# A change to a kernel

A Trainium2 kernel in Tile for eight cores. Each change is traced through the code before it is run; then its result is given, and at the end why.

## The reference

~~~python
import numpy as np
import jax
import jax.numpy as jnp
def _softmax(x, axis=-1):
    return jax.nn.softmax(x, axis=axis)
def _gelu(x):
    return jax.nn.gelu(x, approximate=True)
def _silu(x):
    return jax.nn.silu(x)
def _sigmoid(x):
    return jax.nn.sigmoid(x)
def _layernorm(x, axis=-1, eps=1e-05):
    m = jnp.mean(x, axis=axis, keepdims=True)
    v = jnp.var(x, axis=axis, keepdims=True)
    return (x - m) / jnp.sqrt(v + eps)
def _scatter_add(tgt, idx, src, axis=0):
    return tgt.at[idx].add(src)
def _segment_sum(src, seg, n):
    return jax.ops.segment_sum(src, seg, n)
kernel_name = 'mk_prb_d1_jaxref_r8_40f6f4'
def setup_float32(seed: int=0):
    np.random.seed(seed)
    _w = jnp.asarray
    def _L0_attn_setup():
        import jax, jax.numpy as jnp
        import numpy as np
        import math
        B, S, E = (2, 256, 256)
        H, KVH = (32, 8)
        D = E // H
        THETA, SCALE = (10000.0, 1.0)
        def _rope_cos_sin(seq_len, dim):
            inv_freq = 1.0 / THETA ** (jnp.arange(0, dim, 2, dtype=jnp.float32) / dim)
            t = jnp.arange(seq_len, dtype=jnp.float32) / SCALE
            freqs = jnp.outer(t, inv_freq)
            emb = jnp.concatenate([freqs, freqs], -1)
            return (jnp.cos(emb)[None, :, None, :], jnp.sin(emb)[None, :, None, :])
        def _rotate_half(x):
            d = x.shape[-1] // 2
            return jnp.concatenate([-x[..., d:], x[..., :d]], axis=-1)
        def _apply_rope(x, cos, sin):
            return x * cos + _rotate_half(x) * sin
        key = jax.random.key(0)
        ks = jax.random.split(key, 5)
        sc = 0.02
        return {'x': jax.random.normal(ks[0], (B, S, E), jnp.float32), 'Wq': jax.random.normal(ks[1], (E, E), jnp.float32) * sc, 'Wk': jax.random.normal(ks[2], (KVH * D, E), jnp.float32) * sc, 'Wv': jax.random.normal(ks[3], (KVH * D, E), jnp.float32) * sc, 'Wo': jax.random.normal(ks[4], (E, E), jnp.float32) * sc}
    _L0_attn_in = _L0_attn_setup()
    def _L0_ffn_setup():
        import jax, jax.numpy as jnp
        import numpy as np
        E = 8
        TOP_K = 2
        D = 256
        F = 128
        FS = 256
        B, T = (2, 128)
        key = jax.random.key(0)
        ks = jax.random.split(key, 8)
        s = 0.02
        return {'x': jax.random.normal(ks[0], (B, T, D), dtype=jnp.float32), 'router_w': jax.random.normal(ks[1], (D, E), dtype=jnp.float32) * s, 'shared_gate': jax.random.normal(ks[2], (D, FS), dtype=jnp.float32) * s, 'shared_up': jax.random.normal(ks[3], (D, FS), dtype=jnp.float32) * s, 'shared_down': jax.random.normal(ks[4], (FS, D), dtype=jnp.float32) * s, 'w_gate': jax.random.normal(ks[5], (E, D, F), dtype=jnp.float32) * s, 'w_up': jax.random.normal(ks[6], (E, D, F), dtype=jnp.float32) * s, 'w_down': jax.random.normal(ks[7], (E, F, D), dtype=jnp.float32) * s}
    _L0_ffn_in = _L0_ffn_setup()
    _d = {'L0_attn_x': _L0_attn_in['x'], 'L0_attn_Wq': _L0_attn_in['Wq'], 'L0_attn_Wk': _L0_attn_in['Wk'], 'L0_attn_Wv': _L0_attn_in['Wv'], 'L0_attn_Wo': _L0_attn_in['Wo'], 'L0_ffn_router_w': _L0_ffn_in['router_w'], 'L0_ffn_shared_gate': _L0_ffn_in['shared_gate'], 'L0_ffn_shared_up': _L0_ffn_in['shared_up'], 'L0_ffn_shared_down': _L0_ffn_in['shared_down'], 'L0_ffn_w_gate': _L0_ffn_in['w_gate'], 'L0_ffn_w_up': _L0_ffn_in['w_up'], 'L0_ffn_w_down': _L0_ffn_in['w_down']}
    _x0 = _d['L0_attn_x']
    _d['L0_attn_x'] = jax.random.normal(jax.random.fold_in(jax.random.key(0), 1), (2, 1024, 256), dtype=_x0.dtype)
    del _x0
    return _d
def reference_float32(L0_attn_x, L0_attn_Wq, L0_attn_Wk, L0_attn_Wv, L0_attn_Wo, L0_ffn_router_w, L0_ffn_shared_gate, L0_ffn_shared_up, L0_ffn_shared_down, L0_ffn_w_gate, L0_ffn_w_up, L0_ffn_w_down):
    def _L0_attn_ref(x, Wq, Wk, Wv, Wo):
        import jax, jax.numpy as jnp
        import numpy as np
        import math
        B, S, E = (2, 256, 256)
        H, KVH = (32, 8)
        D = E // H
        THETA, SCALE = (10000.0, 1.0)
        def _rope_cos_sin(seq_len, dim):
            inv_freq = 1.0 / THETA ** (jnp.arange(0, dim, 2, dtype=jnp.float32) / dim)
            t = jnp.arange(seq_len, dtype=jnp.float32) / SCALE
            freqs = jnp.outer(t, inv_freq)
            emb = jnp.concatenate([freqs, freqs], -1)
            return (jnp.cos(emb)[None, :, None, :], jnp.sin(emb)[None, :, None, :])
        def _rotate_half(x):
            d = x.shape[-1] // 2
            return jnp.concatenate([-x[..., d:], x[..., :d]], axis=-1)
        def _apply_rope(x, cos, sin):
            return x * cos + _rotate_half(x) * sin
        b, s, _ = x.shape
        Q = (x @ Wq.T).reshape(b, s, H, D)
        K = (x @ Wk.T).reshape(b, s, KVH, D)
        V = (x @ Wv.T).reshape(b, s, KVH, D)
        cos, sin = _rope_cos_sin(s, D)
        Q = _apply_rope(Q, cos, sin)
        K = _apply_rope(K, cos, sin)
        rep = H // KVH
        K = jnp.repeat(K, rep, axis=2)
        V = jnp.repeat(V, rep, axis=2)
        scores = jnp.einsum('bqhd,bkhd->bhqk', Q, K) / math.sqrt(D)
        probs = jax.nn.softmax(scores, axis=-1)
        out = jnp.einsum('bhqk,bkhd->bqhd', probs, V).reshape(b, s, H * D)
        return out @ Wo.T
    def _L0_ffn_ref(x, router_w, shared_gate, shared_up, shared_down, w_gate, w_up, w_down):
        import jax, jax.numpy as jnp
        import numpy as np
        E = 8
        TOP_K = 2
        D = 256
        F = 128
        FS = 256
        B, T = (2, 128)
        Bx, Tx, Dx = x.shape
        N = Bx * Tx
        xf = x.reshape(N, Dx)
        shared = jax.nn.silu(xf @ shared_gate) * (xf @ shared_up) @ shared_down
        probs = jax.nn.softmax(xf @ router_w, axis=-1)
        topk_vals, topk_ids = jax.lax.top_k(probs, TOP_K)
        combine = jnp.zeros((N, E), dtype=xf.dtype).at[jnp.arange(N)[:, None], topk_ids].add(topk_vals)
        gated = jax.nn.silu(jnp.einsum('nd,edf->enf', xf, w_gate))
        up = jnp.einsum('nd,edf->enf', xf, w_up)
        y = jnp.einsum('enf,efd->end', gated * up, w_down)
        routed = jnp.einsum('ne,end->nd', combine, y)
        return (shared + routed).reshape(Bx, Tx, Dx)
    x = L0_attn_x
    xn = _layernorm(x, axis=-1)
    x = x + _L0_attn_ref(xn, L0_attn_Wq, L0_attn_Wk, L0_attn_Wv, L0_attn_Wo) + _L0_ffn_ref(xn, L0_ffn_router_w, L0_ffn_shared_gate, L0_ffn_shared_up, L0_ffn_shared_down, L0_ffn_w_gate, L0_ffn_w_up, L0_ffn_w_down)
    return x
_drawn_inputs = setup_float32
def setup_float32(seed=0):
    import zlib
    import numpy as np
    out = dict(_drawn_inputs(seed))
    spreads = {}
    factors = {'L0_attn_Wq': 8.0,
     'L0_attn_Wk': 8.0,
     'L0_attn_Wv': 8.0,
     'L0_attn_Wo': 8.0,
     'L0_ffn_router_w': 8.0,
     'L0_ffn_shared_gate': 3.371,
     'L0_ffn_shared_up': 3.324,
     'L0_ffn_shared_down': 3.324,
     'L0_ffn_w_gate': 8.0,
     'L0_ffn_w_up': 8.0,
     'L0_ffn_w_down': 8.0}
    for name, (base, spread) in spreads.items():
        noise = np.random.default_rng([zlib.crc32(name.encode()), seed]).standard_normal(out[name].shape)
        drawn = base * np.exp(spread * noise) if base else spread * noise
        out[name] = jnp.asarray(drawn.astype(out[name].dtype))
    for name, factor in factors.items():
        out[name] = (out[name] * factor).astype(out[name].dtype)
    return out
def setup_inputs():
    return {k: jnp.asarray(v).astype(jnp.bfloat16) for k, v in setup_float32(0).items()}
def reference(**inputs):
    out = reference_float32(**{k: v.astype(jnp.float32) for k, v in inputs.items()})
    return jax.tree.map(lambda v: v.astype(jnp.bfloat16), out)
~~~

## The kernel

This version passes the check below.

~~~python
import math
from contextlib import ExitStack
import numpy as np
import concourse.bass as bass
from concourse import mybir
BF = mybir.dt.bfloat16
F32 = mybir.dt.float32
I16 = mybir.dt.int16
I32 = mybir.dt.int32
ACT = mybir.ActivationFunctionType
ALU = mybir.AluOpType
AX = mybir.AxisListType
SCALE = 1.0 / math.sqrt(8.0)
EPS = 1e-5
SHIFT2 = 3.2 * 3.2 / 8.0
NB = 2
SB = 3
VW = 72
MW = 64 + VW
ALL = [list(range(8))]
COMPACT = (0, 1, 2, 4, 6, 8, 11, 13, 15)
def input_shard_spec():
    return {"L0_attn_x": ("core_a", ("core_b", "hbm"), None)}
def rope_table():
    inv = 1.0 / 10000.0 ** (np.arange(0, 8, 2, dtype=np.float32) / 8)
    fr = np.outer(np.arange(1024, dtype=np.float32), inv).astype(np.float32)
    emb = np.concatenate([fr, fr], -1).astype(np.float64)
    sin = np.sin(emb)
    sin[:, 0:4] *= -1.0
    t = np.concatenate([np.cos(emb), sin], -1).astype(np.float32)
    return np.ascontiguousarray(t.reshape(8, 128, 16).transpose(1, 0, 2).reshape(128, 128))
def kernel(tc, ins, outs):
    nc = tc.nc
    out = outs[0]
    x = ins["L0_attn_x"]
    tab = nc.inline_tensor(rope_table(), name="rope_tab")
    quarter = nc.sync.partition_id() % 4
    with (
        tc.sbuf_pool(name="cst", bufs=1) as cp,
        tc.sbuf_pool(name="wrk", bufs=2) as wp,
        ExitStack() as pools,
        ExitStack() as stack,
    ):
        first = ExitStack()
        pp = first.enter_context(tc.psum_pool(name="pp", bufs=7))
        pz = first.enter_context(tc.psum_pool(name="pz", bufs=1))
        stack.enter_context(tc.manual_schedule())
        wkv = cp.tile([128, 2, 128], BF, name="wkv")
        wq = cp.tile([128, 2, 256], BF, name="wq")
        nc.scalar.dma_start(out=wq[:], in_=ins["L0_attn_Wq"].rearrange("(c p) f -> p c f", p=128))
        nc.scalar.dma_start(out=wkv[:, 0, :], in_=ins["L0_attn_Wk"].rearrange("o (c f) -> (o c) f", c=2))
        nc.scalar.preload_act_table_set("exp_and_others")
        xk = cp.tile([128, 2, 256], BF, name="xk")
        nc.sync.dma_start(out=xk[:], in_=x[0].rearrange("(t p) f -> p t f", p=128))
        cs = cp.tile([128, 2, 16], F32, name="cs")
        nc.sync.dma_start(out=cs[:].rearrange("p t f -> p (t f)"), in_=tab[:, bass.ds(quarter * 32, 32)])
        nc.sync.dma_start(out=wkv[:, 1, :], in_=ins["L0_attn_Wv"].rearrange("o (c f) -> (o c) f", c=2))
        wo = cp.tile([128, 2, 256], BF, name="wo")
        rw = cp.tile([128, 2, 8], BF, name="rw")
        wg = cp.tile([128, 8, 2, 128], BF, name="wg")
        wu = cp.tile([128, 8, 2, 128], BF, name="wu")
        wd = cp.tile([128, 8, 256], BF, name="wd")
        sg = cp.tile([128, 2, 256], BF, name="sg")
        su = cp.tile([128, 2, 256], BF, name="su")
        sd = cp.tile([128, 2, 256], BF, name="sd")
        for w, src in (
            (rw, ins["L0_ffn_router_w"].rearrange("(c p) e -> p c e", p=128)),
            (wo, ins["L0_attn_Wo"].rearrange("(c p) f -> p c f", p=128)),
            (sg, ins["L0_ffn_shared_gate"].rearrange("(p c) f -> p c f", c=2)),
            (su, ins["L0_ffn_shared_up"].rearrange("(p c) f -> p c f", c=2)),
            (wg, ins["L0_ffn_w_gate"].rearrange("e (p c) f -> p e c f", c=2)),
            (wu, ins["L0_ffn_w_up"].rearrange("e (p c) f -> p e c f", c=2)),
        ):
            nc.sync.dma_start(out=w[:], in_=src)
        idb = cp.tile([128, 128], BF, name="idb")
        nc.gpsimd.memset(idb[:], 0.0)
        nc.gpsimd.affine_select(
            out=idb[:], in_=idb[:], compare_op=ALU.not_equal, fill=1.0, base=0, pattern=[[-1, 128]], channel_multiplier=1
        )
        wz = cp.tile([128, 512], BF, name="wz")
        nc.vector.memset(wz[:], 0.0)
        ones = cp.tile([128, 128], BF, name="ones")
        nc.vector.memset(ones[:], 1.0)
        power = cp.tile([128, 1], F32, name="power")
        nc.vector.memset(power[:], -0.5)
        Kp = cp.tile([128, 8, 2, 4, 32], BF, name="Kp")
        Qp = cp.tile([128, 2, 4, 2, 4, 32], BF, name="Qp")
        Va = cp.tile([128, 8 * VW + 32], BF, name="Va")
        Vv = Va[:, 0 : 8 * VW].rearrange("p (k v) -> p k v", v=VW)
        msg = cp.tile([128, 2, MW], BF, name="msg")
        gath = cp.tile([128, 8, 2, MW], BF, name="gath")
        nc.vector.memset(Kp[:].rearrange("p a b c d -> p (a b c d)"), 0.0)
        nc.vector.memset(Qp[:, 0].rearrange("p b c d e -> p (b c d e)"), 0.0)
        nc.vector.memset(Kp[:, :, :, :, 8:9].rearrange("p a b c d -> p (a b c) d"), -1.0)
        nc.gpsimd.memset(msg[:].rearrange("p k v -> p (k v)"), 1.0)
        nc.gpsimd.memset(Va[:, 8 * VW :], 0.0)
        fin = [cp.tile([128, 256], BF, name=f"fin{t}") for t in range(2)]
        flags = cp.tile([1, 16], BF, name="flags")
        nc.gpsimd.memset(flags[:], 0.0)
        WT = cp.tile([128, 2, 384], BF, name="WT")
        wj = cp.tile([128, 128], F32, name="wj")
        wsq = cp.tile([128, 1], F32, name="wsq")
        bm = cp.tile([128, 8], F32, name="bm")
        bmw = cp.tile([128, 8], BF, name="bmw")
        kss = cp.tile([128, 2, 8], F32, name="kss")
        stats = cp.tile([128, 2, 6], F32, name="stats")
        mv = cp.tile([128, 2, 2], F32, name="mv")
        rstd = cp.tile([128, 2, 1], F32, name="rstd")
        csr = cp.tile([128, 2, 16], F32, name="csr")
        xc = cp.tile([128, 2, 256], BF, name="xc")
        xT = cp.tile([128, 2, 2, 128], BF, name="xT")
        KT = cp.tile([128, 8, 2, 128], BF, name="KT")
        QC = cp.tile([128, 512], BF, name="QC")
        QT = [[cp.tile([128, 4, 512], BF, name=f"QT{t}{h}") for h in range(2)] for t in range(2)]
        nc.gpsimd.memset(QT[0][0][:].rearrange("p g f -> p (g f)"), 0.0)
        def warm(w, n, cols=512):
            for _ in range(n):
                nc.tensor.matmul(w[:, 0:cols], lhsT=wz[:, 0:128], rhs=wz[:, 0:cols], start=True, stop=True)
        def rope(eng, dsts, src, c, tmp):
            shape = list(src.shape)
            cc = c[:, :, 0:8].unsqueeze(2).broadcast_to(shape)
            lo = c[:, :, 8:12].unsqueeze(2).broadcast_to(shape[:3] + [4])
            hi = c[:, :, 12:16].unsqueeze(2).broadcast_to(shape[:3] + [4])
            eng.tensor_tensor(tmp[0], src, cc, ALU.mult)
            eng.tensor_tensor(tmp[1][:, :, :, 0:4], src[:, :, :, 4:8], lo, ALU.mult)
            eng.tensor_tensor(tmp[1][:, :, :, 4:8], src[:, :, :, 0:4], hi, ALU.mult)
            for d in dsts:
                eng.tensor_tensor(d, tmp[0], tmp[1], ALU.add)
        ownk = cp.tile([128, 2, 64], F32, name="ownk")
        ownq = cp.tile([128, 3, 128], F32, name="ownq")
        def own_project(po, t, c0, c1):
            for ic in range(2):
                nc.tensor.matmul(po, lhsT=xT[:, t, ic, :], rhs=WT[:, ic, c0:c1], start=ic == 0, stop=ic == 1)
        def k_slots(k0, n):
            return Kp[:, k0 : k0 + n].rearrange("p k h g s -> p k (h g) s")[:, :, :, 0:8]
        def k_rope(eng, t):
            tk = wp.tile([128, 2, 1, 8, 8], F32, name="tk")
            m = msg[:, t : t + 1, 0:64].rearrange("p k (j d) -> p k j d", d=8)
            rope(eng, [k_slots(t, 1), m], ownk[:, t : t + 1, :].rearrange("p k (j d) -> p k j d", d=8), csr[:, t : t + 1, :], [tk[:, 0], tk[:, 1]])
        def k_transpose(pt, k0, n):
            for k in range(n):
                for h in range(2):
                    nc.tensor.transpose(pt[:, k, h, :], Kp[:, k0 + k, h].rearrange("p g s -> p (g s)"), idb[:])
        def k_trans(k0, n=2):
            pt = pm.tile([128, n, 2, 128], BF, name="ptk", tag="m")
            k_transpose(pt, k0, n)
            nc.vector.tensor_copy(KT[:, k0 : k0 + n].rearrange("p k h t -> p (k h t)"), pt[:].rearrange("p k h t -> p (k h t)"))
        poq = {}
        def q_src(t, h):
            return poq[t, h] if (t, h) in poq else ownq[:, 2 * t + h - 1, :]
        def q_project():
            pt = pm.tile([128, 3, 128], F32, name="pq3", tag="m")
            for n in range(3):
                t, h = divmod(n + 1, 2)
                own_project(pt[:, n, :], t, 256 * h, 256 * h + 128)
            nc.vector.tensor_copy(ownq[:], pt[:])
        def fill(n):
            warm(pm.tile([128, 512], F32, name="fill", tag="m"), n)
        def wq1_prep():
            pt = pm.tile([128, 256], BF, name="pw1", tag="m")
            wq_transpose(1, pt, 0)
            wq_copy(nc.vector.tensor_copy, 1, pt, 0)
        def q_dst(t, h):
            return Qp[:, t, :, h].rearrange("p r g s -> p g r s")
        def q_shift(t, h, sq=None):
            if sq is None:
                sq = wp.tile([128, 16, 8], F32, name="sq")
                s3 = q_src(t, h).rearrange("p (h d) -> p h d", d=8)
                nc.vector.tensor_tensor(sq[:], s3, s3, ALU.mult)
            q2 = wp.tile([128, 16], F32, name="q2")
            nc.vector.tensor_reduce(q2[:], sq[:], AX.X, ALU.add)
            pr = wp.tile([128, 4, 4], BF, name="pr")
            nc.vector.tensor_tensor(
                pr[:], q2[:].rearrange("p (j r) -> p j r", r=4), kss[:, t, h * 4 : h * 4 + 4].unsqueeze(2).broadcast_to([128, 4, 4]), ALU.mult
            )
            nc.vector.tensor_scalar(q_dst(t, h)[:, :, :, 8].bitcast(I16), pr[:].bitcast(I16), 0.5, float(0x1FBD), ALU.mult, ALU.add)
        def q_rope(t, h):
            tq = wp.tile([128, 2, 4, 4, 8], F32, name="tq")
            c = csr[:, t : t + 1, :].broadcast_to([128, 4, 16])
            rope(nc.vector, [q_dst(t, h)[:, :, :, 0:8]], q_src(t, h).rearrange("p (j r d) -> p j r d", r=4, d=8), c, [tq[:, 0], tq[:, 1]])
        def q_trans(t, h):
            pt = pm.tile([128, 4, 128], BF, name="ptq", tag="m")
            for r in range(4):
                nc.tensor.transpose(pt[:, r, :], Qp[:, t, r, h].rearrange("p g s -> p (g s)"), idb[:])
            q = wp.tile([128, 4, 128], BF, name="qall")
            nc.vector.tensor_copy(q[:], pt[:])
            for g in range(4):
                gs = slice(32 * g, 32 * g + 32)
                nc.sync.dma_start(out=QT[t][h][gs, g, :], in_=q[gs].rearrange("p r q -> p (r q)"))
        zt = pz.tile([128, 512], F32, name="zt")
        def bank(name, dtype=F32):
            return pp.tile([128, 512 if dtype == F32 else 1024], dtype, name=name, tag="b")
        def wq_copy(eng, oc, pt, o):
            eng(WT[:, :, oc * 256 : oc * 256 + 128], pt[:, o : o + 256].rearrange("p (c o) -> p c o", c=2))
        def wkv_copy(eng, n, pt):
            eng(WT[:, :, 128 + n * 64 : 192 + n * 64], pt[:, 0:128].rearrange("p (o c) -> p c o", c=2))
        def wq_transpose(oc, pt, o):
            for ic in range(2):
                nc.tensor.transpose(pt[:, o + ic * 128 : o + ic * 128 + 128], wq[:, oc, ic * 128 : ic * 128 + 128], idb[:])
        def center(t):
            nc.vector.bn_stats(stats[:, t, :], xk[:, t])
            nc.vector.bn_aggr(mv[:, t, :], stats[:, t, :])
            nc.vector.tensor_scalar(xc[:, t, :], xk[:, t, :], mv[:, t, 0:1], None, ALU.subtract)
        def x_transpose(t, pt):
            for ic in range(2):
                nc.tensor.transpose(pt[:, ic * 128 : ic * 128 + 128], xc[:, t, ic * 128 : ic * 128 + 128], idb[:])
            nc.scalar.copy(xT[:, t].rearrange("p a b -> p (a b)"), pt[:, 0:256])
        def scales(t):
            nc.gpsimd.tensor_scalar(rstd[:, t], mv[:, t, 1:2], EPS, None, ALU.add)
            nc.gpsimd.tensor_tensor(rstd[:, t], rstd[:, t], power[:, 0:1], ALU.pow)
            nc.gpsimd.tensor_scalar(csr[:, t], cs[:, t], rstd[:, t], None, ALU.mult)
        exchange = ExitStack()
        cc = exchange.enter_context(tc.collective(replica_groups=ALL, shared_outs=[gath[:]], sems=1))
        (recv,) = cc.sems
        pwk, pwq = bank("pwk", BF), bank("pwq", BF)
        px = [bank("px0", BF), bank("px1", BF)]
        poq0 = bank("poq0")
        pok = [bank("pok0"), bank("pok1")]
        poq[0, 0] = poq0[:, 0:128]
        warm(zt, 6)
        nc.tensor.transpose(pwk[:, 0:128], wkv[:, 0, :], idb[:])
        wkv_copy(nc.scalar.copy, 0, pwk)
        wq_transpose(0, pwq, 0)
        wq_copy(nc.scalar.copy, 0, pwq, 0)
        nc.vector.tensor_reduce(bm[:], idb[:].rearrange("p (g d) -> p g d", d=16), AX.X, ALU.add)
        center(0)
        scales(0)
        x_transpose(0, px[0])
        center(1)
        scales(1)
        nc.vector.tensor_tensor(wj[:], wkv[:, 0, :], wkv[:, 0, :], ALU.mult)
        nc.vector.tensor_reduce(wsq[:], wj[:], AX.X, ALU.add)
        nc.vector.tensor_scalar(bmw[:], bm[:], wsq[:], SHIFT2, ALU.mult, ALU.mult)
        warm(zt, 1)
        own_project(pok[0][:, 0:192], 0, 0, 192)
        own_project(poq[0, 0], 0, 0, 128)
        nc.scalar.copy(ownk[:, 0], pok[0][:, 128:192])
        sq0 = wp.tile([128, 16, 8], F32, name="sq")
        nc.scalar.activation(sq0[:].rearrange("p h d -> p (h d)"), pok[0][:, 0:128], ACT.Square)
        pws, pwv = bank("pws"), bank("pwv", BF)
        x_transpose(1, px[1])
        nc.tensor.matmul(pws[:, 0:8], lhsT=ones[:], rhs=bmw[:], start=True, stop=True)
        nc.tensor.transpose(pwv[:, 0:128], wkv[:, 1, :], idb[:])
        wkv_copy(nc.scalar.copy, 1, pwv)
        own_project(pok[1][:, 0:64], 1, 128, 192)
        nc.scalar.copy(ownk[:, 1], pok[1][:, 0:64])
        for t in range(2):
            nc.vector.tensor_scalar(kss[:, t, :], pws[:, 0:8], rstd[:, t], rstd[:, t], ALU.mult, ALU.mult)
        q_shift(0, 0, sq0)
        k_rope(nc.gpsimd, 0)
        q_rope(0, 0)
        k_rope(nc.vector, 1)
        pov = bank("pov")
        for t in range(2):
            own_project(pov[:, t * 64 : t * 64 + 64], t, 192, 256)
            v = msg[:, t, 64:MW].rearrange("p (j s) -> p j s", s=9)[:, :, 0:8]
            nc.scalar.activation(v, pov[:, t * 64 : t * 64 + 64].rearrange("p (j d) -> p j d", d=8), ACT.Copy, scale=rstd[:, t, :])
        pk0, pq = bank("pk0", BF), [bank("pqa", BF), bank("pqb", BF)]
        for h in range(2):
            nc.tensor.transpose(pk0[:, h * 128 : h * 128 + 128], Kp[:, 0, h].rearrange("p g s -> p (g s)"), idb[:])
        nc.scalar.copy(KT[:, 0].rearrange("p h t -> p (h t)"), pk0[:, 0:256])
        warm(zt, 2)
        for r in range(4):
            nc.tensor.transpose(pq[r // 2][:, r % 2 * 128 : r % 2 * 128 + 128], Qp[:, 0, r, 0].rearrange("p g s -> p (g s)"), idb[:])
        warm(zt, 1)
        nc.vector.tensor_copy(QC[:, 0:256], pq[0][:, 0:256])
        nc.scalar.copy(QC[:, 256:512], pq[1][:, 0:256])
        for g in range(4):
            gs = slice(32 * g, 32 * g + 32)
            nc.sync.dma_start(out=QT[0][0][gs, g, :], in_=QC[gs])
        nc.sync.dma_start(out=wd[:], in_=ins["L0_ffn_w_down"].rearrange("e p f -> p e f"))
        nc.sync.dma_start(out=sd[:], in_=ins["L0_ffn_shared_down"].rearrange("(c p) f -> p c f", p=128))
        del poq[0, 0]
        first.close()
        psc = pools.enter_context(tc.psum_pool(name="psc", bufs=SB, reuse_waits="tile"))
        pacc = pools.enter_context(tc.psum_pool(name="pacc", bufs=1, reuse_waits="tile"))
        pm = pools.enter_context(tc.psum_pool(name="pm", bufs=1, reuse_waits="tile"))
        inc = cc.remote_dma_broadcast_einops(
            gath[:].rearrange("p r k f -> p r (k f)"), msg[:].rearrange("p k f -> p (k f)"), remote_sem=recv, repeat="R p f -> S p R f"
        )
        cc.wait_inc(recv, inc, acquire=[gath[:]])
        exchange.close()
        nc.gpsimd.tensor_copy(Vv[:, 0:2], msg[:, :, 64:MW])
        others = {}
        for eng in (nc.gpsimd, nc.vector):
            p = eng.partition_id()
            others[eng] = [(p // 4) * 4 + (p + i) % 4 for i in range(1, 4)]
        wop = cp.tile([128, 2, 2, 128], BF, name="wop")
        def wo_split():
            for oc in range(2):
                nc.gpsimd.tensor_copy(wop[:, oc].rearrange("o e (k d) -> o k e d", d=8), wo[:, oc, :].rearrange("o (k e d) -> o k e d", e=2, d=8))
        def clear():
            nc.gpsimd.memset(Qp[:, 1].rearrange("p b c d e -> p (b c d e)"), 0.0)
            for h in range(2):
                nc.gpsimd.memset(QT[1][h][:].rearrange("p g f -> p (g f)"), 0.0)
        nc.gpsimd.memset(QT[0][1][:].rearrange("p g f -> p (g f)"), 0.0)
        def unpack_k():
            for i, s in enumerate(others[nc.vector]):
                k0 = 2 + 2 * i
                src = gath[:, bass.ds(s, 1), :, 0:64].rearrange("p o k (j d) -> p (o k) j d", d=8)
                nc.vector.tensor_copy(k_slots(k0, 2), src)
        def unpack_v():
            for i, s in enumerate(others[nc.gpsimd]):
                k0 = 2 + 2 * i
                nc.gpsimd.tensor_copy(Vv[:, k0 : k0 + 2], gath[:, bass.ds(s, 1), :, 64:MW].rearrange("p o k f -> p (o k) f"))
        wsr = cp.tile([128, 8], F32, name="wsr")
        res = cp.tile([128, 2, 256], F32, name="res")
        xn = cp.tile([128, 2, 256], BF, name="xn")
        xnT = cp.tile([128, 2, 256], BF, name="xnT")
        comb = cp.tile([128, 2, 8], BF, name="comb")
        cb = cp.tile([128, 8, 256], BF, name="cb")
        cdram = nc.dram_tensor("comb_rows", [8, 256], BF)
        hT = cp.tile([128, 10, 256], BF, name="hT")
        WoT = cp.tile([128, 2, 256], BF, name="WoT")
        WoP = cp.tile([128, 2, 256], BF, name="WoP")
        negm = cp.tile([128, 2, 1], F32, name="negm")
        xeT = cp.tile([128, 2, 2, 128], BF, name="xeT")
        def norm():
            for t in range(2):
                nc.gpsimd.tensor_scalar(xn[:, t, :], xk[:, t, :], mv[:, t, 0:1], rstd[:, t, :], ALU.subtract, ALU.mult)
        def ffn_prep():
            pt = pm.tile([128, 2, 2, 128], BF, name="ptx", tag="m")
            for ic in range(2):
                for t in range(2):
                    nc.tensor.transpose(pt[:, ic, t, :], xn[:, t].rearrange("p (f c) -> p c f", c=2)[:, ic, :], idb[:])
            nc.vector.tensor_copy(xnT[:].rearrange("p a b -> p (a b)"), pt[:].rearrange("p a b c -> p (a b c)"))
        def router_prep():
            nc.vector.tensor_scalar(negm[:], mv[:, :, 0:1], -1.0, None, ALU.mult)
            pt = pm.tile([128, 2, 2, 128], BF, name="ptx", tag="m")
            for t in range(2):
                for ic in range(2):
                    nc.tensor.transpose(pt[:, t, ic, :], xk[:, t, ic * 128 : ic * 128 + 128], idb[:])
            nc.vector.tensor_copy(xeT[:], pt[:])
        def router():
            pr = pm.tile([128, 3, 8], F32, name="prt", tag="m")
            for ic in range(2):
                nc.tensor.matmul(pr[:, 2, :], lhsT=ones[:], rhs=rw[:, ic, :], start=ic == 0, stop=ic == 1)
            for t in range(2):
                for ic in range(2):
                    nc.tensor.matmul(pr[:, t, :], lhsT=xeT[:, t, ic, :], rhs=rw[:, ic, :], start=ic == 0, stop=ic == 1)
            nc.vector.tensor_copy(wsr[:], pr[:, 2, :])
            lg = wp.tile([128, 2, 8], F32, name="lg")
            for t in range(2):
                nc.vector.scalar_tensor_tensor(lg[:, t], wsr[:], negm[:, t, :], pr[:, t, :], ALU.mult, ALU.add)
            nc.vector.tensor_tensor(lg[:], lg[:], rstd[:].broadcast_to([128, 2, 8]), ALU.mult)
            m8 = wp.tile([128, 2, 8], F32, name="m8")
            for t in range(2):
                nc.vector.max(m8[:, t], lg[:, t])
            dl = wp.tile([128, 2, 8], F32, name="dl")
            nc.vector.tensor_tensor(dl[:], lg[:], m8[:, :, 0:1].broadcast_to([128, 2, 8]), ALU.subtract)
            mk = wp.tile([128, 2, 8], F32, name="mk")
            for t in range(2):
                nc.vector.tensor_scalar(mk[:, t], lg[:, t], m8[:, t, 1:2], 0.5, ALU.is_ge, ALU.mult)
            return dl, mk
        routed = []
        def router_exp():
            dl, mk = routed.pop()
            pe = wp.tile([128, 2, 8], F32, name="pe")
            nc.scalar.activation(pe[:], dl[:], ACT.Exp)
            routed.append((pe, mk))
        def router_b():
            pe, mk = routed.pop()
            sm = wp.tile([128, 2], F32, name="sm")
            nc.vector.tensor_reduce(sm[:], pe[:], AX.X, ALU.add)
            rs = wp.tile([128, 2], F32, name="rs")
            nc.vector.reciprocal(rs[:], sm[:])
            for t in range(2):
                nc.vector.scalar_tensor_tensor(comb[:, t, :], pe[:, t], rs[:, t : t + 1], mk[:, t], ALU.mult, ALU.mult)
        def spread():
            for t in range(2):
                nc.sync.dma_start(out=cdram[:, t * 128 : t * 128 + 128].rearrange("e p -> p e"), in_=comb[:, t, :])
            nc.sync.dma_start(out=cb[:], in_=cdram[:, :].unsqueeze(0).broadcast_to([128, 8, 256]))
        def ffn_block(b):
            pg = pm.tile([128, 2, 256], F32, name="pg", tag="m")
            for n, (w, s) in enumerate(((wg, sg), (wu, su))):
                for ic in range(2):
                    l = w[:, b, ic, :] if b < 8 else s[:, ic, (b - 8) * 128 : (b - 8) * 128 + 128]
                    nc.tensor.matmul(pg[:, n, :], lhsT=l, rhs=xnT[:, ic, :], start=ic == 0, stop=ic == 1)
            th = wp.tile([128, 256], F32, name="th")
            nc.scalar.activation(th[:], pg[:, 0, :], ACT.Tanh, scale=0.5)
            a = wp.tile([128, 256], F32, name="ag")
            nc.vector.scalar_tensor_tensor(a[:], th[:], 1.0, pg[:, 0, :], ALU.add, ALU.mult)
            if b >= 8:
                nc.vector.scalar_tensor_tensor(hT[:, b, :], a[:], 0.5, pg[:, 1, :], ALU.mult, ALU.mult)
                return
            h = wp.tile([128, 256], F32, name="hh")
            nc.vector.tensor_tensor(h[:], a[:], pg[:, 1, :], ALU.mult)
            nc.gpsimd.tensor_tensor(hT[:, b, :], h[:], cb[:, b, :], ALU.mult)
        downs = {}
        def ffn_down(t, b0, b1):
            if b0 == 0:
                downs[t] = pm.tile([128, 256], F32, name="py", tag="m")
            py = downs[t]
            for i in range(b0, b1):
                b = (i + 8) % 10
                w = wd[:, b, :] if b < 8 else sd[:, b - 8, :]
                nc.tensor.matmul(py[:], lhsT=hT[:, b, t * 128 : t * 128 + 128], rhs=w, start=i == 0, stop=i == 9)
            if b1 == 10:
                nc.vector.tensor_tensor(res[:, t, :], py[:], xk[:, t, :], ALU.add)
        def wo_prep():
            pt = pm.tile([128, 2, 2, 128], BF, name="ptw", tag="m")
            for fc in range(2):
                for oc in range(2):
                    nc.tensor.transpose(pt[:, fc, oc, :], wo[:, oc, fc * 128 : fc * 128 + 128], idb[:])
            nc.vector.tensor_copy(WoT[:].rearrange("p a b -> p (a b)"), pt[:].rearrange("p a b c -> p (a b c)"))
        def wo_prep_split():
            pt = pm.tile([128, 2, 2, 128], BF, name="ptv", tag="m")
            for e in range(2):
                for oc in range(2):
                    nc.tensor.transpose(pt[:, e, oc, :], wop[:, oc, e, :], idb[:])
            nc.vector.tensor_copy(WoP[:].rearrange("p a b -> p (a b)"), pt[:].rearrange("p a b c -> p (a b c)"))
        units = [(0, 0, None), (0, 1, None), (1, None, 0), (1, None, 1)]
        aT = cp.tile([128, 2, 2, 128], BF, name="aT")
        good = cp.tile([128, 4, 16], BF, name="good")
        state = {}
        def misc(shape, dtype, name, last):
            if not last:
                return pm.tile(shape, dtype, name=name, tag="m")
            n = int(np.prod(shape[1:]))
            full = psc.tile([128, NB * 512 * (2 if dtype == BF else 1)], dtype, name=name, tag="sc")
            v = full[0 : shape[0], 0:n]
            return v.rearrange("p (a b c) -> p a b c", b=shape[2], c=shape[3]) if len(shape) == 4 else v
        def finish_a(u, acc):
            ab = wp.tile([128, 4, 128], BF, name="ab")
            f = acc[:].rearrange("p (r q) -> p r q", r=4)
            for r in range(0, 4, 2):
                nc.vector.tensor_copy(ab[:, r : r + 2], f[:, r : r + 2])
            state[u] = ab
        def finish_b(u, check, last=False):
            ab = state[u]
            pt = misc([128, 4, 4, 32], BF, "pta", last)
            for r in range(4):
                nc.tensor.transpose(pt[:, r].rearrange("p g s -> p (g s)"), ab[:, r, :], idb[:])
            rd = wp.tile([128, 4, 4], F32, name="rd")
            nc.vector.reciprocal(rd[:], pt[:, :, :, 8])
            at = wp.tile([128, 4, 4, 8], BF, name="at")
            if units[u][2] is None:
                nc.vector.tensor_tensor(
                    at[:].rearrange("p g r d -> p r g d"), pt[:, :, :, 0:8], rd[:].unsqueeze(3).broadcast_to([128, 4, 4, 8]), ALU.mult
                )
            else:
                av = at[:].rearrange("p a b d -> p (a b) d").rearrange("p (h g j) d -> p h j g d", h=2, g=4)
                for h in range(2):
                    nc.vector.tensor_tensor(
                        av[:, h],
                        pt[:, 2 * h : 2 * h + 2, :, 0:8],
                        rd[:, 2 * h : 2 * h + 2].unsqueeze(3).broadcast_to([128, 2, 4, 8]),
                        ALU.mult,
                    )
            state[u] = at
            if check:
                clamped = wp.tile([128, 4, 4], F32, name="clamped")
                nc.vector.tensor_scalar(clamped[:], pt[:, :, :, 8], 1e-30, 1e30, ALU.max, ALU.min)
                nc.vector.tensor_tensor(good[:, u, :].rearrange("p (r g) -> p r g", g=4), clamped[:], pt[:, :, :, 8], ALU.is_equal)
        def finish_c(u, last=False):
            t, h, part = units[u]
            p2 = misc([128, 128], BF, "pta2", last)
            nc.tensor.transpose(p2[:], state.pop(u)[:].rearrange("p g r d -> p (g r d)"), idb[:])
            nc.vector.tensor_copy(aT[:, t, h if part is None else part, :], p2[:])
        def flag():
            pf = misc([128, 64], F32, "pf", True)
            nc.tensor.matmul(pf[:], lhsT=ones[:], rhs=good[:].rearrange("p a b -> p (a b)"), start=True, stop=True)
            gm = wp.tile([128, 1], F32, name="gm")
            nc.vector.tensor_reduce(gm[:], pf[:], AX.X, ALU.min)
            nc.vector.tensor_scalar(flags[:, 0:1], gm[0:1], 127.5, None, ALU.is_lt)
        def project(u, last):
            t, h, part = units[u]
            po = misc([128, 256], F32, "pop", last)
            if part is None:
                for h in range(2):
                    nc.tensor.matmul(po[:], lhsT=aT[:, t, h, :], rhs=WoT[:, h, :], start=h == 0, stop=h == 1)
                rows = slice(0, 128)
            else:
                rows = slice(64 * part, 64 * part + 64)
                for e in range(2):
                    nc.tensor.matmul(
                        po[rows], lhsT=aT[:, t, part, 64 * e : 64 * e + 64], rhs=WoP[:, e, :], start=e == 0, stop=e == 1, tile_position=(0, 64 * part)
                    )
            nc.vector.tensor_tensor(fin[t][rows, 0:256], po[rows], res[rows, t, :], ALU.add)
        sending = {}
        def ready(u):
            t, h, part = units[u]
            rows = slice(0, 128) if part is None else slice(64 * part, 64 * part + 64)
            block = ExitStack()
            shared = [every[t][rows]] + ([votes[:]] if u == 3 else [])
            cc = block.enter_context(tc.collective(replica_groups=ALL, shared_outs=shared, sems=len(shared)))
            sending[u] = block, cc, rows
        def send(u):
            t = units[u][0]
            block, cc, rows = sending.pop(u)
            recv = cc.sems[0]
            if u == 3:
                voted = cc.remote_dma_broadcast_einops(votes[:], flags[:], remote_sem=cc.sems[1], repeat="R p f -> S p R f")
            inc = cc.remote_dma_broadcast_einops(every[t][rows], fin[t][rows], remote_sem=recv, repeat="R p f -> S p R f")
            cc.wait_inc(recv, inc, acquire=[every[t][rows]])
            if u == 3:
                cc.wait_inc(cc.sems[1], voted, acquire=[votes[:]])
            block.close()
            o = out[:, :, :].flatten().rearrange("(r t p f) -> t p r f", t=2, p=128, f=256)[t][rows]
            nc.sync.dma_start(out=o, in_=every[t][rows])
        def attention(extra, compact):
            acc = {}
            pbuf = {}
            def chunk(m, i, hooks):
                u, kt = divmod(m, 8)
                t, h, part = units[u]
                s = psc.tile([128, NB, 512], F32, name="s", tag="sc")
                if part is None:
                    for n in range(2):
                        g = 2 * i + n
                        gs = slice(32 * g, 32 * g + 32) if m in compact else slice(0, 128)
                        q = QC[gs] if m in compact and u == 0 else QT[t][h][gs, g, :]
                        nc.tensor.matmul(s[:, n, :], lhsT=KT[gs, kt, h, :], rhs=q, start=True, stop=True)
                else:
                    for g in range(4):
                        q = QT[t][i][:, g, :].rearrange("p (r q) -> p r q", r=4)[:, :, 64 * part : 64 * part + 64]
                        nc.tensor.matmul(s[:, g // 2, g % 2 * 256 : g % 2 * 256 + 256], lhsT=KT[:, kt, i, :], rhs=q, start=True, stop=True)
                for f in hooks:
                    f()
                p = wp.tile([128, NB, 512], BF, name="pexp", bufs=6)
                nc.scalar.activation(p[:].rearrange("p a b -> p (a b)"), s[:].rearrange("p a b -> p (a b)"), ACT.Exp, scale=SCALE)
                pbuf[m, i] = p
            def pv(m):
                u, kt = divmod(m, 8)
                t, h, part = units[u]
                if kt == 0:
                    acc[u] = pacc.tile([128, 512], F32, name="acc", tag="acc")
                last = 0 if part is None else 1
                for i in range(last + 1):
                    if m == 31 and i:
                        warm(misc([128, 512], F32, "w31", True), 2)
                    for g in range(4):
                        c = kt * VW + (4 * (h if part is None else i) + g) * 9
                        if part is None:
                            o, p = acc[u][32 * g : 32 * g + 32, :], pbuf[m, g // 2][:, g % 2, :]
                        else:
                            o = acc[u][32 * g : 32 * g + 32, 256 * i : 256 * i + 256]
                            p = pbuf[m, i][:, g // 2, g % 2 * 256 : g % 2 * 256 + 256]
                        nc.tensor.matmul(o, lhsT=Va[:, c : c + 32], rhs=p, start=kt == 0 and i == 0, stop=kt == 7 and i == last, tile_position=(0, 32 * g))
                if kt == 7:
                    finish_a(u, acc.pop(u))
            for m in range(32):
                for i, pos in enumerate("ab"):
                    chunk(m, i, extra.get((m, pos + "0"), ()))
                    for f in extra.get((m, pos), ()):
                        f()
                if m:
                    pv(m - 1)
            pv(31)
            warm(misc([128, 512], F32, "wend", True), 2)
        every = [cp.tile([128, 8, 256], BF, name=f"every{t}") for t in range(2)]
        votes = cp.tile([1, 8, 16], BF, name="votes")
        extra = {}
        def add(m, pos, *fs):
            extra.setdefault((m, pos), []).extend(fs)
        def each(f, *args):
            return [lambda a=a: f(*a) for a in args]
        k_trans(1, 1)
        add(0, "b", *each(fill, (1,)))
        add(1, "a", *each(fill, (3,)))
        add(1, "b", unpack_k, unpack_v, norm, clear, wo_split, *each(k_trans, (2,)))
        add(2, "a", *each(k_trans, (4,)))
        add(2, "b", *each(k_trans, (6,)))
        add(3, "a", wq1_prep)
        add(3, "b", q_project)
        add(4, "a", *each(q_shift, (0, 1)))
        add(4, "b", *each(q_rope, (0, 1)))
        add(5, "a", router_prep)
        add(5, "b", *each(q_trans, (0, 1)))
        add(6, "a", ffn_prep)
        add(6, "b", lambda: routed.append(router()))
        add(7, "a", router_exp, *each(q_shift, (1, 0)))
        add(7, "b", router_b, spread, *each(q_rope, (1, 0)))
        add(8, "b", *each(q_shift, (1, 1)))
        add(9, "b", *each(q_rope, (1, 1)))
        add(10, "a", *each(finish_b, (0, True)))
        add(10, "b", *each(q_trans, (1, 0)))
        add(12, "a", *each(finish_c, (0,)))
        add(12, "b", *each(q_trans, (1, 1)))
        add(18, "b", wo_prep)
        add(20, "b", wo_prep_split)
        add(18, "a", *each(finish_b, (1, True)))
        add(20, "a", *each(finish_c, (1,)))
        blocks = (8, 9, 11, 13, 14, 15, 16, 17, 19, 21)
        for i, m in enumerate(blocks):
            add(m, "a0", *each(ffn_block, ((i + 8) % 10,)))
        for t in range(2):
            for i in range(5):
                n = 45 + 5 * t + i
                add(n // 2, "ab"[n % 2], *each(ffn_down, (t, 2 * i, 2 * i + 2)))
        add(25, "b", *each(ready, (1,)))
        add(27, "b", *each(project, (1, False)), *each(send, (1,)))
        add(28, "a", *each(finish_b, (2, True)), *each(ready, (2,)))
        add(28, "b", *each(finish_c, (2,)))
        add(29, "a", *each(project, (2, False)))
        add(29, "b", *each(send, (2,)))
        add(31, "a", *each(ready, (3,)))
        attention(extra, COMPACT)
        finish_b(3, True, True)
        finish_c(3, True)
        flag()
        project(3, True)
        send(3)
        stack.close()
        bad = cp.tile([1, 1], I32, name="bad")
        nc.vector.tensor_reduce(bad[:], votes[:, :, 0:1], AX.XY, ALU.max)
        redo = nc.values_load(bad[0:1, 0:1], min_val=0, max_val=1)
        with tc.If(redo > 0, preferred_fallthrough_block=False):
            for t in range(2):
                for h in range(2):
                    for g in range(4):
                        for r in range(4):
                            s = psc.tile([128, NB, 512], F32, name="smax", tag="sc")
                            for n in range(2):
                                nc.tensor.matmul(
                                    s[:, n, :],
                                    lhsT=QT[t][h][32 * g : 32 * g + 8, g, r * 128 : r * 128 + 128],
                                    rhs=KT[32 * g : 32 * g + 8, 4 * n : 4 * n + 4, h, :],
                                    start=True,
                                    stop=True,
                                )
                            nc.vector.tensor_reduce(Qp[:, t, r, h, g, 8:9], s[:, 0:2].rearrange("p a b -> p (a b)"), AX.X, ALU.max)
                for h in range(2):
                    q_trans(t, h)
            redo_extra = {}
            for u in range(3):
                redo_extra[8 * u + 9, "b"] = [lambda u=u: (finish_b(u, False), finish_c(u))]
            attention(redo_extra, ())
            finish_b(3, False)
            finish_c(3)
            for u in range(1, 4):
                project(u, False)
                ready(u)
                send(u)
~~~

## The check

Each version is built for the chip and then run in the instruction-level simulator with its race detector on. The run must end, and the outputs must be finite and agree with the reference within bounds. A version can fail by a data race, a semaphore race, a deadlock, NaN or inf, wrong values, a read of memory that it has not written, or a refusal by the build. The simulator fills memory that was never written with NaN and refuses most reads of bytes that still belong to an earlier tile. Tile gives a tile its slot at its first write; tiles of one tag take their slots in the order in which the code first writes them, while other ready work may be reordered; a deadlock over slots is found when the kernel is built. The race detector takes semaphore waits and drains, with what follows from them, as order. Queue order serves between TensorE's matmuls and transposes, except in the row-tile case below; on another engine it does not order a compute instruction's write after an earlier compute instruction's read, whatever the distance. It also counts as data races, when nothing orders them, two engines on one PSUM bank and 32-partition quadrant, reads included; two matmuls from different row tiles of one tiling mode into one bank and quadrant; and two Pool instructions in which different Q7 cores both read or both write the same 16 partitions, the cores being counted from each operand's start partition. A wait on an engine's compute instruction covers its earlier compute instructions. Most reads of SBUF or PSUM bytes last written under another tensor's name are refused, padding included.

## Change 1, to the kernel above

~~~diff
--- before.py
+++ after.py
@@ -386,17 +386,13 @@
             h = wp.tile([128, 256], F32, name="hh")
             nc.vector.tensor_tensor(h[:], a[:], pg[:, 1, :], ALU.mult)
             nc.gpsimd.tensor_tensor(hT[:, b, :], h[:], cb[:, b, :], ALU.mult)
-        downs = {}
         def ffn_down(t, b0, b1):
-            if b0 == 0:
-                downs[t] = pm.tile([128, 256], F32, name="py", tag="m")
-            py = downs[t]
+            py = pm.tile([128, 256], F32, name="py", tag="m")
             for i in range(b0, b1):
                 b = (i + 8) % 10
                 w = wd[:, b, :] if b < 8 else sd[:, b - 8, :]
-                nc.tensor.matmul(py[:], lhsT=hT[:, b, t * 128 : t * 128 + 128], rhs=w, start=i == 0, stop=i == 9)
-            if b1 == 10:
-                nc.vector.tensor_tensor(res[:, t, :], py[:], xk[:, t, :], ALU.add)
+                nc.tensor.matmul(py[:], lhsT=hT[:, b, t * 128 : t * 128 + 128], rhs=w, start=i == b0, stop=i == b1 - 1)
+            nc.vector.tensor_tensor(res[:, t, :], py[:], res[:, t, :] if b0 else xk[:, t, :], ALU.add)
         def wo_prep():
             pt = pm.tile([128, 2, 2, 128], BF, name="ptw", tag="m")
             for fc in range(2):
@@ -431,8 +427,10 @@
             pt = misc([128, 4, 4, 32], BF, "pta", last)
             for r in range(4):
                 nc.tensor.transpose(pt[:, r].rearrange("p g s -> p (g s)"), ab[:, r, :], idb[:])
+            clamped = wp.tile([128, 4, 4], F32, name="clamped")
+            nc.vector.tensor_scalar(clamped[:], pt[:, :, :, 8], 1e-30, 1e30, ALU.max, ALU.min)
             rd = wp.tile([128, 4, 4], F32, name="rd")
-            nc.vector.reciprocal(rd[:], pt[:, :, :, 8])
+            nc.vector.reciprocal(rd[:], clamped[:])
             at = wp.tile([128, 4, 4, 8], BF, name="at")
             if units[u][2] is None:
                 nc.vector.tensor_tensor(
@@ -449,8 +447,6 @@
                     )
             state[u] = at
             if check:
-                clamped = wp.tile([128, 4, 4], F32, name="clamped")
-                nc.vector.tensor_scalar(clamped[:], pt[:, :, :, 8], 1e-30, 1e30, ALU.max, ALU.min)
                 nc.vector.tensor_tensor(good[:, u, :].rearrange("p (r g) -> p r g", g=4), clamped[:], pt[:, :, :, 8], ALU.is_equal)
         def finish_c(u, last=False):
             t, h, part = units[u]
@@ -517,7 +513,7 @@
                         nc.tensor.matmul(s[:, g // 2, g % 2 * 256 : g % 2 * 256 + 256], lhsT=KT[:, kt, i, :], rhs=q, start=True, stop=True)
                 for f in hooks:
                     f()
-                p = wp.tile([128, NB, 512], BF, name="pexp", bufs=6)
+                p = wp.tile([128, NB, 512], BF, name="pexp", bufs=8)
                 nc.scalar.activation(p[:].rearrange("p a b -> p (a b)"), s[:].rearrange("p a b -> p (a b)"), ACT.Exp, scale=SCALE)
                 pbuf[m, i] = p
             def pv(m):
@@ -542,10 +538,11 @@
             for m in range(32):
                 for i, pos in enumerate("ab"):
                     chunk(m, i, extra.get((m, pos + "0"), ()))
+                    if m > 1 and i == 0:
+                        pv(m - 2)
                     for f in extra.get((m, pos), ()):
                         f()
-                if m:
-                    pv(m - 1)
+            pv(30)
             pv(31)
             warm(misc([128, 512], F32, "wend", True), 2)
         every = [cp.tile([128, 8, 256], BF, name=f"every{t}") for t in range(2)]
@@ -564,36 +561,33 @@
         add(3, "a", wq1_prep)
         add(3, "b", q_project)
         add(4, "a", *each(q_shift, (0, 1)))
-        add(4, "b", *each(q_rope, (0, 1)))
-        add(5, "a", router_prep)
-        add(5, "b", *each(q_trans, (0, 1)))
-        add(6, "a", ffn_prep)
+        add(4, "b", ffn_prep, *each(q_rope, (0, 1)))
+        add(5, "a", *each(q_trans, (0, 1)))
+        add(6, "a", router_prep)
         add(6, "b", lambda: routed.append(router()))
         add(7, "a", router_exp, *each(q_shift, (1, 0)))
-        add(7, "b", router_b, spread, *each(q_rope, (1, 0)))
+        add(7, "b", router_b, spread)
+        add(8, "a", *each(q_rope, (1, 0)))
         add(8, "b", *each(q_shift, (1, 1)))
-        add(9, "b", *each(q_rope, (1, 1)))
         add(10, "a", *each(finish_b, (0, True)))
-        add(10, "b", *each(q_trans, (1, 0)))
+        add(10, "b", *each(q_rope, (1, 1)))
         add(12, "a", *each(finish_c, (0,)))
+        add(11, "a", *each(q_trans, (1, 0)))
         add(12, "b", *each(q_trans, (1, 1)))
-        add(18, "b", wo_prep)
-        add(20, "b", wo_prep_split)
-        add(18, "a", *each(finish_b, (1, True)))
+        for t in range(2):
+            add(14, "ab"[t], *each(ffn_down, (t, 0, 4)))
+            add(25, "ab"[t], *each(ffn_down, (t, 4, 10)))
+        add(16, "a", wo_prep)
+        add(18, "a", wo_prep_split)
+        add(18, "b", *each(finish_b, (1, True)))
         add(20, "a", *each(finish_c, (1,)))
-        blocks = (8, 9, 11, 13, 14, 15, 16, 17, 19, 21)
-        for i, m in enumerate(blocks):
-            add(m, "a0", *each(ffn_block, ((i + 8) % 10,)))
-        for t in range(2):
-            for i in range(5):
-                n = 45 + 5 * t + i
-                add(n // 2, "ab"[n % 2], *each(ffn_down, (t, 2 * i, 2 * i + 2)))
+        for i in range(10):
+            add(5 + 2 * i, "b0", *each(ffn_block, ((i + 8) % 10,)))
         add(25, "b", *each(ready, (1,)))
-        add(27, "b", *each(project, (1, False)), *each(send, (1,)))
-        add(28, "a", *each(finish_b, (2, True)), *each(ready, (2,)))
-        add(28, "b", *each(finish_c, (2,)))
-        add(29, "a", *each(project, (2, False)))
-        add(29, "b", *each(send, (2,)))
+        add(26, "a", *each(project, (1, False)), *each(send, (1,)))
+        add(26, "b", *each(finish_b, (2, True)), *each(ready, (2,)))
+        add(27, "b", *each(finish_c, (2,)))
+        add(28, "a", *each(project, (2, False)), *each(send, (2,)))
         add(31, "a", *each(ready, (3,)))
         attention(extra, COMPACT)
         finish_b(3, True, True)
~~~

### Trace

1. The diff, hunk by hunk.
 - `ffn_down`: takes a fresh `py` (tag "m", one bank) per call; `start`/`stop` per call; `res[:, t, :]` becomes an in-place sum.
 - `finish_b`: `clamped` is always made and feeds the reciprocal; the old pair of lines goes.
 - `pexp`: bufs 6 to 8.
 - `attention`: `pv(m - 2)` after chunk a, instead of `pv(m - 1)` after chunk b; `pv(30)` is added at the end.
 - Schedule: `ffn_prep`, `router_prep`, `q_rope`, `q_trans`, `wo_prep`, `finish_*`, `ffn_block`, `ffn_down`, `project`, `ready` and `send` move.

2. `ffn_down` arithmetic. Calls are (t,0,4) at m=14 and (t,4,10) at m=25. The first runs i=0..3, b=8,9,0,1, with start at i=0 and stop at i=3. The second runs i=4..9, b=2..7, with start at i=4 and stop at i=9. All ten blocks appear once. The first adds `xk`; the second has `b0`=4, so it adds `res[:, t, :]`. Is the operand legal? `py` is the only PSUM input, `res` is fp32 SBUF, and output and input views are identical, so no partial overlap exists. Each group starts with a clearing matmul, so it does not depend on bits left by the previous user of the bank.

3. Is `hT` written before these reads? `add(5 + 2 * i, "b0", ...)` puts i=0..9 at m=5,7,...,23. Blocks 8,9,0,1 come at m=5,7,9,11, before 14. Blocks 2..7 come at m=13,15,17,19,21,23, before 25. Every slice is written in time.

4. Inputs of `ffn_block`. The first call, at 5 b0, reads `xnT`, written by `ffn_prep` at (4,"b"), which reads `xn` from `norm` at (1,"b"). The first routed block is i=2, at m=9; it reads `cb`. `spread` at (7,"b") writes `cb` from `comb`, which `router_b` wrote just before. Router chain: `router_prep` 6a writes `xeT` and `negm`, `router()` 6b reads them, `router_exp` 7a pops and appends, `router_b` 7b pops. `ffn_block(9)` at 7 b0 sits between and does not touch `routed`. Tanh and Exp are in one table set, as the Trainium skill's page on ScalarE activation LUTs lists.

5. Tag "m" has one slot. Does any tile stay live while another wants it? The old `py` lived over several hooks; the new one is read by the add inside its call. `pg`, `ptx`, `prt`, `ptq`, `pta`, `pta2` and `pop` are each filled and read within one function. In `b0` the tanh precedes the chunk's Exp in program order, and the matmuls it needs were issued earlier. No cycle is formed over this slot.

6. Attention by hand. m=0 and m=1 call no `pv`. m=2: chunk(2,0), `pv(0)`, hooks, chunk(2,1). m=3: `pv(1)`. m=9: `pv(7)`, with `finish_a(0)`. m=10: `pv(8)` allocates the new `acc`. m=31: `pv(29)`, then `pv(30)`, `pv(31)`. All 32 run once and in order. Could a probability tile be overwritten while needed? Just before `pv(m-2)`, tiles of m-2 (two), m-1 (two) and m (one) are live: five. Chunk(m,1) follows after two become free in issue order. Eight slots hold this with room.

7. `acc` has one slot. Unit u ends in `pv(8u+7)` at m=8u+9, where `finish_a` reads it; `acc` of u+1 is first written at m=8u+10. The copies to `ab` are issued before, so the slot is released by them. The split units clear at i=0 only, and the second half lands on cleared bits as an overwrite; the order i=0 then i=1 is kept.

8. Are V rows ready? `pv(0)` and `pv(1)` read at most column 72+27+32=131, below 144, which the copy from `msg` fills. `pv(2)` runs at m=4, after `unpack_v` at 1b. The K transposes keep their places ahead of chunks 1, 2, 4 and 6.

9. Finish order. `finish_a` comes at 9a, 17a, 25a and after the loop. `finish_b` comes at 10a, 18b, 26b and after. `finish_c` comes at 12a, 20a, 27b and after. `state[u]` is always present. In the redo, `(8 * u + 9, "b")` now comes just half a trip after `finish_a` at 8u+9 "a"; is it still after? `pv(m - 2)` runs at i=0, before position "b", so the key exists.

10. `clamped`. Shape [128,4,4] in and out, matching `rd` and `pt[:, :, :, 8]`. The clamp has one PSUM input, the reciprocal has none, and `is_equal` has one. For sums inside 1e-30..1e30 the reciprocal is unchanged; outside, the check still compares against the unclamped `pt`, so the vote still fires. The tile is also allocated in the redo, where it is written before it is read.

11. Q path. `q_shift(0,1)` 4a, `q_rope(0,1)` 4b, `q_trans(0,1)` 5a; QT[0][1] is first used at m=8. `q_shift(1,0)` 7a, `q_rope` 8a, `q_trans` 11a. `q_shift(1,1)` 8b, `q_rope` 10b, `q_trans` 12b. QT[1] is first used at m=16, and `clear` at 1b precedes all. Nothing reads an unfilled block.

12. Projection. `project(1)` at 26a needs `WoT` (16a), `aT[:,0,0]` (12a), `aT[:,0,1]` (20a) and `res[:,0]` (25a). `project(2)` at 28a needs `WoP` (18a), `aT[:,1,0]` (27b) and `res[:,1]` (25b).

13. Collectives. `ready(1)` 25b, `send(1)` 26a closes its block; `ready(2)` 26b, `send(2)` 28a closes; `ready(3)` 31a, `send(3)` after the loop. The blocks never overlap, and each `fin` row range is written before its send. Each wait uses its own block's semaphore and the count returned by its own broadcast. `send(2)` reads `fin[1][0:64]`, while `project(3)` writes rows 64..127.

14. PSUM collisions and row tiles. 3×2 + 1 + 1 = 8 banks, as before. Compact chunks use different row tiles, but n=0 and n=1 go to separate banks. An Exp reader sits between successive users of each `psc` slot, so reuse goes through ScalarE. `w31` and `wend` follow full-row chunks.

15. SBUF. `pexp` grows by 2×2048 = 4096 bytes per partition. The large constants (QT 16 KiB, `every` 8 KiB, eight to ten buffers of 4 to 5 KiB) with the rest come to around 90 KiB; with `wrk` the sum stays far below about 208 KiB.

16. Weighing. No fault was found. The riskiest new access is the in-place accumulation of `res` across m=14 and m=25 with project(1) at 26a; `add(25, "ab"[t], ...)` completes both sums ahead of it. Next is the two-step lag of `pv`, closed by `bufs=8` and by `finish_b` at 10a, 18b and 26b. The forecast is that the version should pass.

Verdict before the run: it passes the check (chance of passing: 90 in 100).

### Result

The version passed the check.

## Why change 1 passed

A near version produced NaN or inf:

~~~text
concourse.bass_interp.WorkerFailure: Worker process crashed during simulation: 1 (exit code 1), 2 (exit code 1), 3 (exit code 1), 4 (exit code 1), 5 (exit code 1), 6 (exit code 1), 7 (exit code 1), 8 (exit code 1)
Worker 1 raised bass_rust.NonfiniteError: rd_643 has 16384 nonfinite elements, 100%
(The other workers' errors are in this exception's `raised`, and on stderr.)
~~~

From that version to this one (the hunks that bear on the fault; 4 others are left out):

~~~diff
--- before.py
+++ after.py
@@ -13,5 +13,5 @@
 SCALE = 1.0 / math.sqrt(8.0)
 EPS = 1e-5
-SHIFT2 = 3000.0
+SHIFT2 = 3.2 * 3.2 / 8.0
 NB = 2
 SB = 3
@@ -432,6 +428,8 @@
             for r in range(4):
                 nc.tensor.transpose(pt[:, r].rearrange("p g s -> p (g s)"), ab[:, r, :], idb[:])
+            clamped = wp.tile([128, 4, 4], F32, name="clamped")
+            nc.vector.tensor_scalar(clamped[:], pt[:, :, :, 8], 1e-30, 1e30, ALU.max, ALU.min)
             rd = wp.tile([128, 4, 4], F32, name="rd")
-            nc.vector.reciprocal(rd[:], pt[:, :, :, 8])
+            nc.vector.reciprocal(rd[:], clamped[:])
             at = wp.tile([128, 4, 4, 8], BF, name="at")
             if units[u][2] is None:
@@ -450,6 +448,4 @@
             state[u] = at
             if check:
-                clamped = wp.tile([128, 4, 4], F32, name="clamped")
-                nc.vector.tensor_scalar(clamped[:], pt[:, :, :, 8], 1e-30, 1e30, ALU.max, ALU.min)
                 nc.vector.tensor_tensor(good[:, u, :].rearrange("p (r g) -> p r g", g=4), clamped[:], pt[:, :, :, 8], ALU.is_equal)
         def finish_c(u, last=False):
~~~

The change could break most easily at the softmax denominators. `finish_b` divides by `pt[:, :, :, 8]`, the sum of the exponentials. The subtracted shift is only an estimate that grows with the square root of `SHIFT2`, so a sum can underflow to zero.

The near version had `SHIFT2 = 3000.0`. Its shift is larger by about sqrt(3000/1.28) = 48. It also used `nc.vector.reciprocal(rd[:], pt[:, :, :, 8])` with no clamp. Its message names `rd_643` as 100% nonfinite, which fits all sums being zero and their reciprocals infinite. The `is_equal` vote that would call the redo comes later, so it could not help. The rule comes from the message: a nonfinite `rd` ends the run.

The passing version has `SHIFT2 = 3.2 * 3.2 / 8.0`, which keeps the sums in range. It also has `nc.vector.reciprocal(rd[:], clamped[:])`, which bounds the reciprocal at 1e30 even for a zero sum. The kernel before the change clamped only for the vote, not for the reciprocal, which was protected by `SHIFT2` alone. Whether the clamp alone suffices in the near version is not run.

The lagged accumulation holds because `pv(m - 2)` puts `finish_a` before each `finish_b`. Both `ffn_down` groups start with their own clearing matmul.

On a chip. No chip run of this version is shown, and a pass in the simulator leaves that open.

The trace in hindsight. The forecast was right. Step 10 decided the clamp. It checked legality and the vote, but did not say that a zero sum would make the unclamped reciprocal infinite, and step 16 ranked other accesses as riskiest.

Step 14 is false in "An Exp reader sits between successive users of each `psc` slot". `w31` and `wend` have no reader, and `pta`, `pta2`, `pf`, `pop` and `smax` are read by VectorE.

Step 15 rested on a rough sum, "around 90 KiB"; its `pexp` growth, 2×2048 = 4096 bytes, recounts correctly.

The pass settles the slot, lag and schedule doubts of steps 5, 6, 7 and 9 in the build and on the paths that the simulator ran.

To carry over. When a softmax subtracts an estimated shift and a later vote triggers a redo, check that the reciprocal stays finite for a zero sum, because the vote comes after the division.
